# A change to a kernel

A Trainium2 kernel in Tile. Each change is traced through the code before it is run; then its result is given, and at the end why.

## The inputs

The reference program's inputs, by name, type and shape:

~~~text
L0_attn_x: float32 [16, 512, 256]
L0_attn_ln1_g: float32 [256]
L0_attn_ln1_b: float32 [256]
L0_attn_ln2_g: float32 [256]
L0_attn_ln2_b: float32 [256]
L0_attn_W_qkv: float32 [256, 768]
L0_attn_W_O: float32 [256, 256]
L0_attn_b_O: float32 [256]
L0_attn_W_ug: float32 [256, 384]
L0_attn_b_ug: float32 [384]
L0_attn_B_w: float32 [256, 128]
L0_attn_A: float32 [128]
L0_attn_C_w: float32 [128, 256]
L0_attn_mlp_W1: float32 [256, 1024]
L0_attn_mlp_b1: float32 [1024]
L0_attn_mlp_W2: float32 [1024, 256]
L0_attn_mlp_b2: float32 [256]
L0_ffn_gate_w: float32 [256, 8]
L0_ffn_dense_1_w: float32 [8, 1024, 256]
L0_ffn_dense_1_b: float32 [8, 1024]
L0_ffn_dense_2_w: float32 [8, 256, 512]
L0_ffn_dense_2_b: float32 [8, 256]
L0_c: float32 [16, 256]
L0_wmod: float32 [256, 1536]
~~~

## The kernel

This version passes the check below. Lines that stand in the diff are not repeated here, as marked.

~~~python
from contextlib import ExitStack
import concourse.bass as bass
import concourse.tile as tile
from concourse import mybir
# ... lines 5 to 10 stand in the diff
PSUM = bass.MemoryType.PSUM
DRAM = bass.MemoryType.DRAM
P = 128
D = 256
KC = D // P
HEADS = 16
DH = D // HEADS
WIN = 64
S_DIM = 128
SEQ = 512
NT = SEQ // P
NWIN = SEQ // WIN
MLP = 4 * D
NE = 8
FF = 512
FC = FF // P
LIMIT = 9.0
# ... lines 28 to 33 stand in the diff
    tc: tile.TileContext,
    x,
    cT,
    wmod,
    cols,
    rows,
    a_col,
    wqkv,
    wo,
    wub,
    wg,
    wc,
    mw1,
    mw2,
    b1,
    gate_w,
    e_w1,
    e_b1,
    e_w2,
    e_b2,
    out,
):
    nc = tc.nc
    NB = x.shape[0]
    const = ctx.enter_context(tc.tile_pool(name="const", bufs=1))
    dram = ctx.enter_context(tc.tile_pool(name="dram", bufs=1, space=DRAM))
    ident = const.tile([P, P], F32, name="ident")
# ... lines 61 to 69 stand in the diff
        cT_sb = mp.tile([P, KC, NB], F32, name="cT_sb")
        nc.sync.dma_start(out=cT_sb, in_=cT)
        wm = mp.tile([P, KC, 6 * D], F32, name="wm")
        nc.sync.dma_start(out=wm, in_=wmod)
        sg = mp.tile([P, KC, NB], F32, name="sg")
        nc.scalar.activation(sg, cT_sb, AF.Sigmoid)
        sc = mp.tile([P, KC, NB], F32, name="sc")
        nc.vector.tensor_mul(sc, cT_sb, sg)
        mod = mp.tile([NB, 6, D], F32, name="mod")
        for i in range(3):
            pm = mps.tile([NB, 2, D], F32, tag="pm", bufs=2, name=f"pm{i}")
            for k in range(KC):
                nc.tensor.matmul(
                    pm.rearrange("n a d -> n (a d)"),
                    sc[:, k, :],
                    wm[:, k, i * 2 * D : (i + 1) * 2 * D],
                    start=(k == 0),
# ... lines 87 to 112 stand in the diff
        for t in range(NT):
            nc.vector.bn_stats(st[:, t, :], src[:, t, :])
            nc.vector.bn_aggr(mv[:, t, :], st[:, t, :])
        rs = pool.tile([P, NT], F32, tag="rs", name=f"rs_{tag}")
        nc.scalar.activation(rs, mv[:, :, 1], AF.Sqrt, bias=eps)
        nc.vector.reciprocal(rs, rs)
        return mv, rs
    def normalize(dst, src, mv, rs):
        for t in range(NT):
            nc.vector.tensor_scalar(
# ... lines 123 to 134 stand in the diff
        wqkv_sb = load(wqkv, "wqkv_sb")
        wub_sb = load(wub, "wub_sb")
        a_sb = load(a_col, "a_sb")
        wg_sb = load(wg, "wg_sb")
        wo_sb = load(wo, "wo_sb")
        wc_sb = load(wc, "wc_sb")
# ... lines 141 to 155 stand in the diff
            nc.gpsimd.affine_select(
                out=m, in_=m, compare_op=ALU.is_gt, fill=NEG, base=0,
                pattern=[[1, 2 * WIN]], channel_multiplier=-1,
            )
            nc.gpsimd.affine_select(
# ... lines 161 to 170 stand in the diff
            pattern=[[-DH, P // DH]], channel_multiplier=1,
        )
        nc.gpsimd.affine_select(
# ... lines 174 to 180 stand in the diff
        def to_features(src, dst, scale_i, off, b):
            for k in range(KC):
                pt = ps.tile([P, SEQ], F32, tag="mm", name=f"pt_{scale_i}_{b}_{k}")
                for t in range(NT):
                    nc.tensor.transpose(
                        pt[:, t * P : (t + 1) * P], src[:, t, k * P : (k + 1) * P], ident
                    )
                nc.scalar.activation(
                    dst[:, k, off : off + SEQ],
                    pt,
                    AF.Identity,
                    bias=cols_sb[:, scale_i + 1, k : k + 1],
                    scale=cols_sb[:, scale_i, k : k + 1],
                )
        def front(b):
# ... lines 196 to 213 stand in the diff
                pq = ps.tile([P, SEQ], F32, tag="mm", name=f"pq_{b}_{c}")
                for k in range(KC):
                    nc.tensor.matmul(
                        pq, wqkv_sb[:, k, c * P : (c + 1) * P], xnT[:, k, WIN:],
                        start=(k == 0), stop=(k == KC - 1),
                    )
                if c < KC:
                    nc.vector.tensor_scalar_mul(q[:, 0, c, :], pq, par[:, 0:1])
# ... lines 222 to 228 stand in the diff
                    for k in range(KC):
                        nc.tensor.matmul(
                            pv[:, i, :],
                            xnT[:, k, (n + i) * WIN : (n + i + 2) * WIN],
                            wqkv_sb[:, k, 2 * D : 3 * D],
                            start=(k == 0), stop=(k == KC - 1),
                        )
                if n % 4:
                    nc.vector.tensor_copy(v[:, n : n + 2, :], pv)
                else:
                    nc.scalar.copy(v[:, n : n + 2, :], pv)
            pd = ps.tile([P, SEQ], F32, tag="mm", name=f"pd_{b}")
            for k in range(KC):
                nc.tensor.matmul(
                    pd, wd_sb[:, k, :], xnT[:, k, WIN:], start=(k == 0), stop=(k == KC - 1)
                )
            dr = sb.tile([P, SEQ], F32, tag="dr", bufs=1, name=f"dr_{b}")
            nc.scalar.activation(dr, pd, AF.Identity, bias=cols_sb[:, 4, 0:1])
            t["s"] = s = sb.tile([P, SEQ], F32, tag="s", name=f"s_{b}")
            nc.vector.tensor_tensor_scan(s, a_bc, dr, 0.0, ALU.mult, ALU.add)
            t["g"] = g = sb.tile([P, NT, D], F32, tag="g", name=f"g_{b}")
            for tt in range(0, NT, 2):
                pg = ps.tile([P, 2, D], F32, tag="mm", name=f"pg_{b}_{tt}")
                for i in range(2):
                    for k in range(KC):
                        nc.tensor.matmul(
                            pg[:, i, :],
                            xnT[:, k, WIN + (tt + i) * P : WIN + (tt + i + 1) * P],
                            wg_sb[:, k, :],
                            start=(k == 0), stop=(k == KC - 1),
                        )
                nc.vector.tensor_add(
                    g[:, tt : tt + 2, :], pg, row_sb[:, 0, :].unsqueeze(1).to_broadcast([P, 2, D])
                )
            nc.scalar.activation(g, g, AF.Sigmoid)
            return t
        def scores(b, t, qt, j):
            q, kT = t["q"], t["k"]
            rs = slice(32 * j, 32 * j + 32)
            sc = ps.tile([P, 4, 2 * WIN], F32, tag="sc", name=f"sc_{b}_{qt}_{j}")
            for c in range(KC):
                for e in range(2):
                    for half in range(2):
                        n = 2 * qt + half
                        nc.tensor.matmul(
                            sc[half * WIN : (half + 1) * WIN, 2 * c + e, :],
                            q[rs, e, c, n * WIN : (n + 1) * WIN],
                            kT[rs, c, n * WIN : (n + 2) * WIN],
                            start=True, stop=True,
                        )
            sm = sb.tile([P, 4, 2 * WIN], F32, tag="sm", bufs=3, name=f"sm_{b}_{qt}_{j}")
            mk = mask0 if qt == 0 else mask
            nc.vector.tensor_add(sm, sc, mk.unsqueeze(1).to_broadcast([P, 4, 2 * WIN]))
            nm = small.tile([P, 4], F32, tag="nm", name=f"nm_{b}_{qt}_{j}")
            nc.vector.tensor_reduce(out=nm, in_=sm, axis=AX.X, op=ALU.max, negate=True)
            return sm, nm
        def attend(b, t, qt, j, sm, nm, sums, po):
            for i in range(4):
                hd = (i // 2) * (HEADS // KC) + 2 * j + i % 2
                nc.scalar.activation(
                    sm[:, i, :], sm[:, i, :], AF.Exp, bias=nm[:, i : i + 1],
                    accum_out=sums[:, hd : hd + 1],
                )
            pp = ps.tile([P, 4, P], F32, tag="pp", name=f"pp_{b}_{qt}_{j}")
            for i in range(4):
                nc.tensor.transpose(pp[:, i, :], sm[:, i, :], ident)
            pT = sb.tile([P, 4, P], F32, tag="pT", bufs=3, name=f"pT_{b}_{qt}_{j}")
            if j % 2:
                nc.scalar.copy(pT, pp)
            else:
                nc.vector.tensor_copy(pT, pp)
            for i in range(4):
                hd = (i // 2) * (HEADS // KC) + 2 * j + i % 2
                for half in range(2):
                    nc.tensor.matmul(
                        po[half * WIN : (half + 1) * WIN, hd * DH : (hd + 1) * DH],
                        pT[:, i, half * WIN : (half + 1) * WIN],
                        t["v"][:, 2 * qt + half, hd * DH : (hd + 1) * DH],
                        start=True, stop=True,
                    )
        def attention(b, t):
            x2 = t["x2"] = sb.tile([P, NT, D], F32, tag="x2", name=f"x2_{b}")
            units = [(qt, j) for qt in range(NT) for j in range(4)]
            ahead = {0: scores(b, t, *units[0])}
            for u, (qt, j) in enumerate(units):
                if u + 1 < len(units):
                    ahead[u + 1] = scores(b, t, *units[u + 1])
                if j == 0:
                    sums = small.tile([P, HEADS], F32, tag="sums", name=f"sums_{b}_{qt}")
                    po = ps.tile([P, D], F32, tag="po", bufs=1, name=f"po_{b}_{qt}")
                attend(b, t, qt, j, *ahead.pop(u), sums, po)
                if j == 3:
                    mix(b, t, qt, sums, po, x2)
        def mix(b, t, qt, sums, po, x2):
            nc.vector.reciprocal(sums, sums)
            o = sb.tile([P, D], F32, tag="o", name=f"o_{b}_{qt}")
            nc.vector.tensor_mul(
                o.rearrange("p (h e) -> p h e", e=DH),
                po.rearrange("p (h e) -> p h e", e=DH),
                sums.unsqueeze(2).to_broadcast([P, HEADS, DH]),
            )
            pt = ps.tile([P, KC, P], F32, tag="pp", name=f"pot_{b}_{qt}")
            for c in range(KC):
                nc.tensor.transpose(pt[:, c, :], o[:, c * P : (c + 1) * P], ident)
            oT = sb.tile([P, KC, P], F32, tag="oT", name=f"oT_{b}_{qt}")
            nc.scalar.copy(oT, pt)
            pa = ps.tile([P, 2, D], F32, tag="pa", bufs=1, name=f"pa_{b}_{qt}")
            st = t["s"][:, qt * P : (qt + 1) * P]
            for c in range(KC):
                nc.tensor.matmul(pa[:, 0, :], oT[:, c, :], wo_sb[:, c, :], start=(c == 0), stop=False)
            nc.tensor.matmul(pa[:, 0, :], st, wcn_sb, start=False, stop=True)
            nc.tensor.matmul(pa[:, 1, :], st, wc_sb, start=True, stop=True)
            d = sb.tile([P, D], F32, tag="d", name=f"d_{b}_{qt}")
            nc.vector.tensor_add(d, pa[:, 0, :], row_sb[:, 1, :])
            nc.vector.tensor_mul(d, d, t["g"][:, qt, :])
            nc.vector.tensor_add(d, d, pa[:, 1, :])
            nc.gpsimd.tensor_add(x2[:, qt, :], d, t["h"][:, qt, :])
        def back(b, t):
            x2, mr = t["x2"], t["rows"]
            xn = sb.tile([P, NT, D], F32, tag="xn", bufs=1, name=f"xn2_{b}")
            normalize(xn, x2, *mean_rstd(small, x2, f"c{b}"))
            hT = sb.tile([P, KC, SEQ], F32, tag="hT", bufs=1, name=f"hT_{b}")
            to_features(xn, hT, 2, 0, b)
            nc.gpsimd.tensor_add(x2, x2, row_sb[:, 2, :].unsqueeze(1).to_broadcast([P, NT, D]))
            m = sb.tile([P, MLP // P, SEQ], F32, tag="m", bufs=1, name=f"m_{b}")
            for f in range(MLP // P):
                pm = ps.tile([P, SEQ], F32, tag="mm", name=f"pmlp_{b}_{f}")
                for k in range(KC):
                    nc.tensor.matmul(
                        pm, mw1_sb[:, k, f * P : (f + 1) * P], hT[:, k, :],
                        start=(k == 0), stop=(k == KC - 1),
                    )
                nc.scalar.activation(m[:, f, :], pm, AF.Gelu, bias=b1_sb[:, f : f + 1])
            for tt in range(0, NT, 2):
                py = ps.tile([P, 2, D], F32, tag="mm", name=f"py_{b}_{tt}")
                for i in range(2):
                    for f in range(MLP // P):
                        nc.tensor.matmul(
                            py[:, i, :],
                            m[:, f, (tt + i) * P : (tt + i + 1) * P],
                            mw2_sb[:, f, :],
                            start=(f == 0), stop=(f == MLP // P - 1),
                        )
# ... lines 372 to 406 stand in the diff
            oh = small.tile([P, NT, NE], F32, tag="oh", name=f"oh_{tag}")
            nc.vector.tensor_tensor(oh, lg, mx.unsqueeze(2).to_broadcast([P, NT, NE]), ALU.is_equal)
            nc.vector.tensor_mul(oh, oh, rev)
            first = small.tile([P, NT], F32, tag="first", name=f"first_{tag}")
# ... lines 411 to 439 stand in the diff
            nc.vector.tensor_copy(lg, pg)
            m1, oh1 = one_hot(lg, f"{b}_0")
# ... lines 442 to 526 stand in the diff
    import concourse.bacc as bacc
    from concourse.bass_utils import run_bass_kernel_spmd
    a = {k: np.asarray(v) for k, v in inputs.items()}
    def at(name):
        return a["L0_attn_" + name]
    def ff(name):
        return a["L0_ffn_" + name]
    def chunked(m):
        return m.reshape(-1, P, *m.shape[1:]).swapaxes(0, 1)
    x = at("x")
    col = np.stack(
        [chunked(at(n)) for n in ("ln1_g", "ln1_b", "ln2_g", "ln2_b")]
        + [np.stack([at("b_ug")[:S_DIM], at("b_ug")[:S_DIM]], 1)],
        1,
    )
    args = {
        "x": x,
        "cT": chunked(a["L0_c"].T),
        "wmod": chunked(a["L0_wmod"]),
        "cols": col,
        "rows": np.stack([at("b_ug")[S_DIM:], at("b_O"), at("mlp_b2")]),
        "a_col": at("A")[:, None],
        "wqkv": chunked(at("W_qkv")),
        "wo": chunked(at("W_O")),
        "wub": np.stack([chunked(at("W_ug")[:, :S_DIM]), chunked(at("B_w"))], 1),
        "wg": chunked(at("W_ug")[:, S_DIM:]),
        "wc": at("C_w"),
        "mw1": chunked(at("mlp_W1")),
        "mw2": chunked(at("mlp_W2")),
        "b1": chunked(at("mlp_b1")),
        "gate_w": chunked(ff("gate_w")),
        "e_w1": ff("dense_1_w").reshape(NE, FF, 2, KC, P).transpose(0, 4, 3, 2, 1),
        "e_b1": ff("dense_1_b").reshape(NE, FC, P, 2).transpose(2, 0, 3, 1),
        "e_w2": ff("dense_2_w").reshape(NE, D, FC, P).transpose(0, 3, 2, 1),
        "e_b2": ff("dense_2_b"),
    }
    args = {k: np.ascontiguousarray(v) for k, v in args.items()}
    nc = bacc.Bacc("TRN2", target_bir_lowering=False, num_devices=1)
    aps = [
        nc.dram_tensor(f"in_{k}", v.shape, mybir.dt.from_np(v.dtype), kind="ExternalInput").ap()
        for k, v in args.items()
    ]
    out = nc.dram_tensor("out_0", x.shape, F32, kind="ExternalOutput").ap()
    with tile.TileContext(nc) as tc:
        block_kernel(tc, *aps, out)
    r = run_bass_kernel_spmd(nc, [{f"in_{k}": v for k, v in args.items()}], core_ids=[0])
    return r.results[0]["out_0"]
~~~

## The check

Each version is built for the chip and then run in the instruction-level simulator with its race detector on. The run must end, and the outputs must be finite and agree with the reference within bounds. A version can fail by a data race, a semaphore race, a deadlock, NaN or inf, wrong values, a read of memory that it has not written, or a refusal by the build. The simulator fills memory that was never written with NaN and refuses most reads of bytes that still belong to an earlier tile. Tile gives a tile its slot at its first write; tiles of one tag take their slots in the order in which the code first writes them, while other ready work may be reordered; a deadlock over slots is found when the kernel is built.

## Change 1, to the kernel above

~~~diff
--- before.py
+++ after.py
@@ -5,6 +5,7 @@
 from concourse._compat import with_exitstack
 from concourse.masks import make_identity
 F32 = mybir.dt.float32
+I32 = mybir.dt.int32
 AF = mybir.ActivationFunctionType
 ALU = mybir.AluOpType
 AX = mybir.AxisListType
@@ -28,6 +29,13 @@
 ALPHA = 1.702
 EPS = 1e-5
 NEG = -1.0e30
+TS = 256
+TS_LOG = 8
+TOKENS = 16 * SEQ
+NTOK = TOKENS // P
+CAP = TS + TOKENS
+NTILE = (2 * TOKENS + NE * (TS - 1)) // TS
+NROW = NE * CAP + (NE + 1) * TS
 @with_exitstack
 def block_kernel(
     ctx: ExitStack,
@@ -61,9 +69,58 @@
     make_identity(nc, ident)
     eps = const.tile([P, 1], F32, name="eps")
     nc.vector.memset(eps, EPS)
-    modT = const.tile([P, 2, KC, NB], F32, name="modT")
-    mod_d = dram.tile([NB, 4, D], F32, name="mod_d")
-    mid_d = [dram.tile([P, NT, D], F32, name=f"mid_d{b}") for b in range(NB)]
+    mod_d = dram.tile([NB, 6, D], F32, name="mod_d")
+    h_d = dram.tile([TOKENS, 2 * D], F32, name="h_d")
+    place_d = dram.tile([NROW, 2], F32, name="place_d")
+    out_rows = out.rearrange("b s d -> (b s) d")
+    w = ctx.enter_context(tc.tile_pool(name="w", bufs=1))
+    wexp = ctx.enter_context(tc.tile_pool(name="wexp", bufs=2))
+    with tc.tile_pool(name="zero", bufs=1) as zp:
+        zero = zp.tile([P, NE * CAP * 2 // P], F32, name="zero")
+        nc.vector.memset(zero, 0.0)
+        nc.sync.dma_start(
+            out=place_d[: NE * CAP, :].rearrange("(p r) c -> p (r c)", p=P), in_=zero
+        )
+        idle = zp.tile([P, NE + 1, 2, 2], F32, name="idle")
+        nc.vector.memset(idle, 0.0)
+        nc.gpsimd.iota(
+            idle[:, :, :, 0], pattern=[[0, NE + 1], [1, 2]], base=0, channel_multiplier=2,
+            allow_small_or_imprecise_dtypes=True,
+        )
+        nc.sync.dma_start(
+            out=place_d[NE * CAP :, :].rearrange("(q p h) c -> p q h c", p=P, h=2), in_=idle
+        )
+    ones = w.tile([P, P], F32, name="ones")
+    nc.vector.memset(ones, 1.0)
+    one8 = w.tile([P, NE], F32, name="one8")
+    nc.vector.memset(one8, 1.0)
+    lower = w.tile([P, P], F32, name="lower")
+    nc.gpsimd.memset(lower, 1.0)
+    nc.gpsimd.affine_select(
+        out=lower, in_=lower, compare_op=ALU.is_gt, fill=0.0, base=0,
+        pattern=[[1, P]], channel_multiplier=-1,
+    )
+    tok0 = w.tile([P, NTOK], F32, name="tok0")
+    nc.gpsimd.iota(
+        tok0, pattern=[[P, NTOK]], base=0, channel_multiplier=1,
+        allow_small_or_imprecise_dtypes=True,
+    )
+    jcol = w.tile([P, NTILE], F32, name="jcol")
+    nc.gpsimd.iota(
+        jcol, pattern=[[1, NTILE]], base=0, channel_multiplier=0,
+        allow_small_or_imprecise_dtypes=True,
+    )
+    rev = w.tile([P, NT, NE], F32, name="rev")
+    first_place = w.tile([P, NT, NE], F32, name="first_place")
+    for e in range(NE):
+        nc.gpsimd.memset(rev[:, :, e], float(NE - e))
+        nc.gpsimd.memset(first_place[:, :, e], float(e * CAP + TS))
+    seen = w.tile([P, NE], F32, name="seen")
+    nc.gpsimd.memset(seen, 0.0)
+    gate_sb = w.tile([P, KC, NE], F32, name="gate_sb")
+    nc.sync.dma_start(out=gate_sb, in_=gate_w)
+    eb2 = w.tile([NE, D], F32, name="eb2")
+    nc.sync.dma_start(out=eb2, in_=e_b2)
     with tc.tile_pool(name="mod", bufs=1) as mp, tc.tile_pool(
         name="mod_ps", bufs=1, space=PSUM
     ) as mps:
@@ -87,26 +144,19 @@
                     stop=(k == KC - 1),
                 )
             nc.vector.tensor_copy(mod[:, 2 * i : 2 * i + 2, :], pm)
-        m4 = mp.tile([NB, 4, D], F32, name="m4")
-        nc.vector.tensor_copy(m4[:, 0, :], mod[:, 0, :])
-        nc.vector.tensor_scalar_add(m4[:, 1, :], mod[:, 1, :], 1.0)
-        for dst, src in ((2, 2), (3, 5)):
-            mag = mp.tile([NB, D], F32, tag="mag", bufs=2, name=f"mag{dst}")
+        m6 = mp.tile([NB, 6, D], F32, name="m6")
+        for dst, src in ((0, 0), (3, 3)):
+            nc.vector.tensor_copy(m6[:, dst, :], mod[:, src, :])
+            nc.vector.tensor_scalar_add(m6[:, dst + 1, :], mod[:, src + 1, :], 1.0)
+        for src in (2, 5):
+            mag = mp.tile([NB, D], F32, tag="mag", bufs=2, name=f"mag{src}")
             nc.scalar.activation(mag, mod[:, src, :], AF.Abs)
             nc.vector.tensor_scalar_max(mag, mag, 0.25)
-            sgn = mp.tile([NB, D], F32, tag="sgn", bufs=2, name=f"sgn{dst}")
+            sgn = mp.tile([NB, D], F32, tag="sgn", bufs=2, name=f"sgn{src}")
             nc.vector.tensor_scalar(sgn, mod[:, src, :], 0.0, 2.0, ALU.is_ge, ALU.mult)
             nc.vector.tensor_scalar_add(sgn, sgn, -1.0)
-            nc.vector.tensor_mul(m4[:, dst, :], sgn, mag)
-        nc.sync.dma_start(out=mod_d, in_=m4)
-        pt = mps.tile([P, 2, KC, NB], F32, tag="ptm", name="ptm")
-        for i in range(2):
-            for k in range(KC):
-                nc.tensor.transpose(
-                    pt[:, i, k, :], mod[:, 3 + i, k * P : (k + 1) * P], ident[:NB, :NB]
-                )
-        nc.vector.tensor_copy(modT[:, 0], pt[:, 0])
-        nc.vector.tensor_scalar_add(modT[:, 1], pt[:, 1], 1.0)
+            nc.vector.tensor_mul(m6[:, src, :], sgn, mag)
+        nc.sync.dma_start(out=mod_d, in_=m6)
     def mean_rstd(pool, src, tag):
         st = pool.tile([P, NT, nc.vector.BN_STATS_DIM], F32, tag="st", name=f"st_{tag}")
         mv = pool.tile([P, NT, nc.vector.BN_AGGR_DIM], F32, tag="mv", name=f"mv_{tag}")
@@ -123,12 +173,12 @@
                 dst[:, t, :], src[:, t, :], mv[:, t, 0:1], rs[:, t : t + 1], ALU.subtract, ALU.mult
             )
     with ExitStack() as p1:
-        w = p1.enter_context(tc.tile_pool(name="w1", bufs=1))
+        w1p = p1.enter_context(tc.tile_pool(name="w1", bufs=1))
         sb = p1.enter_context(tc.tile_pool(name="sb1", bufs=2))
-        small = p1.enter_context(tc.tile_pool(name="small1", bufs=4))
+        small = p1.enter_context(tc.tile_pool(name="small1", bufs=3))
         ps = p1.enter_context(tc.tile_pool(name="ps1", bufs=2, space=PSUM))
         def load(ap, name):
-            t = w.tile(list(ap.shape), F32, name=name)
+            t = w1p.tile(list(ap.shape), F32, name=name)
             nc.sync.dma_start(out=t, in_=ap)
             return t
         cols_sb = load(cols, "cols_sb")
@@ -141,15 +191,15 @@
         b1_sb = load(b1, "b1_sb")
         mw1_sb = load(mw1, "mw1_sb")
         mw2_sb = load(mw2, "mw2_sb")
-        row_sb = w.tile([P, 3, D], F32, name="row_sb")
+        row_sb = w1p.tile([P, 3, D], F32, name="row_sb")
         nc.sync.dma_start(out=row_sb, in_=rows.partition_broadcast(P))
-        wcn_sb = w.tile([P, D], F32, name="wcn_sb")
+        wcn_sb = w1p.tile([P, D], F32, name="wcn_sb")
         nc.scalar.mul(wcn_sb, wc_sb, -1.0)
-        wd_sb = w.tile([P, KC, S_DIM], F32, name="wd_sb")
+        wd_sb = w1p.tile([P, KC, S_DIM], F32, name="wd_sb")
         nc.vector.tensor_add(wd_sb, wub_sb[:, 0], wub_sb[:, 1])
-        a_bc = w.tile([P, SEQ], F32, name="a_bc")
+        a_bc = w1p.tile([P, SEQ], F32, name="a_bc")
         nc.vector.tensor_copy(a_bc, a_sb.to_broadcast([P, SEQ]))
-        mask = w.tile([P, 2 * WIN], F32, name="mask")
+        mask = w1p.tile([P, 2 * WIN], F32, name="mask")
         nc.gpsimd.memset(mask, 0.0)
         for half in range(2):
             m = mask[half * WIN : (half + 1) * WIN, :]
@@ -161,10 +211,10 @@
                 out=m, in_=m, compare_op=ALU.is_ge, fill=NEG, base=WIN,
                 pattern=[[-1, 2 * WIN]], channel_multiplier=1,
             )
-        mask0 = w.tile([P, 2 * WIN], F32, name="mask0")
+        mask0 = w1p.tile([P, 2 * WIN], F32, name="mask0")
         nc.gpsimd.tensor_copy(mask0, mask)
         nc.gpsimd.memset(mask0[0:WIN, 0:WIN], NEG)
-        blk = w.tile([P, P // DH], F32, name="blk")
+        blk = w1p.tile([P, P // DH], F32, name="blk")
         nc.gpsimd.memset(blk, DH**-0.5)
         nc.gpsimd.affine_select(
             out=blk, in_=blk, compare_op=ALU.is_ge, fill=0.0, base=0,
@@ -174,7 +224,7 @@
             out=blk, in_=blk, compare_op=ALU.is_ge, fill=0.0, base=DH - 1,
             pattern=[[DH, P // DH]], channel_multiplier=-1,
         )
-        par = w.tile([P, 2], F32, name="par")
+        par = w1p.tile([P, 2], F32, name="par")
         nc.vector.tensor_reduce(
             out=par, in_=blk.rearrange("p (a b) -> p b a", b=2), axis=AX.X, op=ALU.add
         )
@@ -196,18 +246,18 @@
             t = {}
             t["x"] = x_sb = sb.tile([P, NT, D], F32, tag="x", name=f"x_{b}")
             nc.sync.dma_start(out=x_sb, in_=x[b].rearrange("(t p) d -> p t d", p=P))
-            t["rows"] = mr = sb.tile([P, 3, D], F32, tag="mr", name=f"mr_{b}")
-            nc.sync.dma_start(out=mr, in_=mod_d[b, 0:3, :].partition_broadcast(P))
+            t["rows"] = mr = sb.tile([P, 6, D], F32, tag="mr", name=f"mr_{b}")
+            nc.sync.dma_start(out=mr, in_=mod_d[b].partition_broadcast(P))
             t["h"] = h = sb.tile([P, NT, D], F32, tag="h", name=f"h_{b}")
             normalize(h, x_sb, *mean_rstd(small, x_sb, f"a{b}"))
             nc.gpsimd.tensor_mul(h, h, mr[:, 1, :].unsqueeze(1).to_broadcast([P, NT, D]))
             nc.gpsimd.tensor_add(h, h, mr[:, 0, :].unsqueeze(1).to_broadcast([P, NT, D]))
             xn = sb.tile([P, NT, D], F32, tag="xn", bufs=1, name=f"xn_{b}")
             normalize(xn, h, *mean_rstd(small, h, f"b{b}"))
-            t["xnT"] = xnT = sb.tile([P, KC, WIN + SEQ], F32, tag="xnT", name=f"xnT_{b}")
+            t["xnT"] = xnT = sb.tile([P, KC, WIN + SEQ], F32, tag="xnT", bufs=1, name=f"xnT_{b}")
             nc.gpsimd.memset(xnT[:, :, 0:WIN], 0.0)
             to_features(xn, xnT, 0, WIN, b)
-            t["q"] = q = sb.tile([P, 2, KC, SEQ], F32, tag="q", name=f"q_{b}")
+            t["q"] = q = sb.tile([P, 2, KC, SEQ], F32, tag="q", bufs=1, name=f"q_{b}")
             t["k"] = kT = sb.tile([P, KC, WIN + SEQ], F32, tag="k", name=f"k_{b}")
             nc.gpsimd.memset(kT[:, :, 0:WIN], 0.0)
             for c in range(2 * KC):
@@ -222,7 +272,7 @@
                     nc.scalar.activation(q[:, 1, c, :], pq, AF.Identity, scale=par[:, 1:2])
                 else:
                     nc.scalar.copy(kT[:, c - KC, WIN:], pq)
-            t["v"] = v = sb.tile([P, NWIN, D], F32, tag="v", name=f"v_{b}")
+            t["v"] = v = sb.tile([P, NWIN, D], F32, tag="v", bufs=1, name=f"v_{b}")
             for n in range(0, NWIN, 2):
                 pv = ps.tile([P, 2, D], F32, tag="mm", name=f"pv_{b}_{n}")
                 for i in range(2):
@@ -372,35 +422,6 @@
                 nc.vector.tensor_add(x2[:, tt : tt + 2, :], py, x2[:, tt : tt + 2, :])
             nc.gpsimd.tensor_mul(x2, x2, mr[:, 2, :].unsqueeze(1).to_broadcast([P, NT, D]))
             nc.gpsimd.tensor_add(x2, x2, t["x"])
-            nc.gpsimd.dma_start(out=mid_d[b], in_=x2)
-        cur = front(0)
-        for b in range(NB):
-            attention(b, cur)
-            nxt = front(b + 1) if b + 1 < NB else None
-            back(b, cur)
-            cur = nxt
-    with ExitStack() as p2:
-        w = p2.enter_context(tc.tile_pool(name="w2", bufs=1))
-        sb = p2.enter_context(tc.tile_pool(name="sb2", bufs=2))
-        small = p2.enter_context(tc.tile_pool(name="small2", bufs=4))
-        ps = p2.enter_context(tc.tile_pool(name="ps2", bufs=1, space=PSUM))
-        gate_sb = w.tile([P, KC, NE], F32, name="gate_sb")
-        nc.sync.dma_start(out=gate_sb, in_=gate_w)
-        eb1 = w.tile([P, NE, 2, FC], F32, name="eb1")
-        nc.sync.dma_start(out=eb1, in_=e_b1)
-        eb2 = w.tile([NE, D], F32, name="eb2")
-        nc.sync.dma_start(out=eb2, in_=e_b2)
-        rev = w.tile([P, NT, NE], F32, name="rev")
-        for e in range(NE):
-            nc.gpsimd.memset(rev[:, :, e], float(NE - e))
-        ew1, ew2 = [], []
-        def load_expert(e):
-            w1 = w.tile([P, KC, 2, FF], F32, name=f"ew1_{e}")
-            nc.sync.dma_start(out=w1, in_=e_w1[e])
-            w2 = w.tile([P, FC, D], F32, name=f"ew2_{e}")
-            nc.sync.dma_start(out=w2, in_=e_w2[e])
-            ew1.append(w1)
-            ew2.append(w2)
         def one_hot(lg, tag):
             mx = small.tile([P, NT], F32, tag="mx", name=f"mx_{tag}")
             nc.vector.tensor_reduce(out=mx, in_=lg, axis=AX.X, op=ALU.max)
@@ -411,29 +432,52 @@
             nc.vector.tensor_reduce(out=first, in_=oh, axis=AX.X, op=ALU.max)
             nc.vector.tensor_tensor(oh, oh, first.unsqueeze(2).to_broadcast([P, NT, NE]), ALU.is_equal)
             return mx, oh
-        def route(b):
-            y = sb.tile([P, NT, D], F32, tag="y", name=f"y_{b}")
-            nc.sync.dma_start(out=y, in_=mid_d[b])
-            gb = sb.tile([P, D], F32, tag="gb", name=f"gb_{b}")
-            nc.sync.dma_start(out=gb, in_=mod_d[b, 3, :].partition_broadcast(P))
-            yn = sb.tile([P, NT, D], F32, tag="yn", bufs=1, name=f"yn_{b}")
-            normalize(yn, y, *mean_rstd(small, y, f"d{b}"))
-            hT = sb.tile([P, KC, SEQ], F32, tag="hT2", name=f"hT2_{b}")
+        def others(pl, both, pr):
+            far = float(NROW)
+            nr = small.tile([P, NT, NE], F32, tag="nr", bufs=1, name="nr")
+            nc.vector.tensor_sub(nr, tok0[:, :NT].unsqueeze(2).to_broadcast([P, NT, NE]), pr)
+            over = small.tile([P, NT, NE], F32, tag="over", bufs=1, name="over")
+            nc.vector.tensor_single_scalar(over, nr, float(TS), ALU.is_ge)
+            nc.vector.tensor_max(over, over, both)
+            nc.vector.tensor_add(nr, nr, first_place)
+            nc.vector.scalar_tensor_tensor(nr, over, far, nr, ALU.mult, ALU.add)
+            ni = small.tile([P, NT, NE], I32, tag="ni", bufs=1, name="ni")
+            nc.vector.tensor_scalar_add(ni, nr, -float(TS))
+            none = small.tile([P, NT, 2], F32, tag="none", bufs=1, name="none")
+            nc.gpsimd.memset(none, 0.0)
+            nc.gpsimd.tensor_copy(none[:, :, 0], tok0[:, :NT])
+            for e in range(NE):
+                for i in range(NT):
+                    nc.gpsimd.indirect_dma_start(
+                        out=place_d,
+                        out_offset=bass.IndirectOffsetOnAxis(ap=ni[:, i, e : e + 1], axis=0),
+                        in_=none[:, i, :], in_offset=None,
+                        bounds_check=NROW - 1, oob_is_err=False,
+                    )
+        def route(b, t):
+            x2, mr = t["x2"], t["rows"]
+            hn = sb.tile([P, NT, D], F32, tag="xn", bufs=1, name=f"hn_{b}")
+            normalize(hn, x2, *mean_rstd(small, x2, f"d{b}"))
+            nc.gpsimd.tensor_mul(hn, hn, mr[:, 4, :].unsqueeze(1).to_broadcast([P, NT, D]))
+            nc.gpsimd.tensor_add(hn, hn, mr[:, 3, :].unsqueeze(1).to_broadcast([P, NT, D]))
+            mine = h_d[b * SEQ : (b + 1) * SEQ, :].rearrange("(t p) d -> p t d", p=P)
+            nc.sync.dma_start(out=mine[:, :, :D], in_=hn)
+            nc.sync.dma_start(
+                out=mine[:, :, D:], in_=mr[:, 5, :].unsqueeze(1).to_broadcast([P, NT, D])
+            )
+            hT = sb.tile([P, KC, SEQ], F32, tag="hT", bufs=1, name=f"hTg_{b}")
             for k in range(KC):
-                pt = ps.tile([P, SEQ], F32, tag="aux", name=f"pt2_{b}_{k}")
-                for t in range(NT):
+                pt = ps.tile([P, SEQ], F32, tag="mm", name=f"ptg_{b}_{k}")
+                for i in range(NT):
                     nc.tensor.transpose(
-                        pt[:, t * P : (t + 1) * P], yn[:, t, k * P : (k + 1) * P], ident
-                    )
-                nc.scalar.activation(
-                    hT[:, k, :], pt, AF.Identity,
-                    bias=modT[:, 0, k, b : b + 1], scale=modT[:, 1, k, b : b + 1],
-                )
-            pg = ps.tile([P, NT, NE], F32, tag="aux", name=f"pgate_{b}")
-            for t in range(NT):
+                        pt[:, i * P : (i + 1) * P], hn[:, i, k * P : (k + 1) * P], ident
+                    )
+                nc.scalar.copy(hT[:, k, :], pt)
+            pg = ps.tile([P, NT, NE], F32, tag="mm", name=f"pgate_{b}")
+            for i in range(NT):
                 for k in range(KC):
                     nc.tensor.matmul(
-                        pg[:, t, :], hT[:, k, t * P : (t + 1) * P], gate_sb[:, k, :],
+                        pg[:, i, :], hT[:, k, i * P : (i + 1) * P], gate_sb[:, k, :],
                         start=(k == 0), stop=(k == KC - 1),
                     )
             lg = small.tile([P, NT, NE], F32, tag="lg", name=f"lg_{b}")
@@ -442,85 +486,203 @@
             rest = small.tile([P, NT, NE], F32, tag="rest", name=f"rest_{b}")
             nc.vector.scalar_tensor_tensor(rest, oh1, NEG, lg, ALU.mult, ALU.add)
             m2, oh2 = one_hot(rest, f"{b}_1")
-            r2 = small.tile([P, NT], F32, tag="r2", name=f"r2_{b}")
-            nc.vector.tensor_sub(r2, m2, m1)
-            nc.scalar.activation(r2, r2, AF.Exp)
-            r1 = small.tile([P, NT], F32, tag="r1", name=f"r1_{b}")
-            nc.vector.tensor_scalar_add(r1, r2, 1.0)
-            nc.vector.reciprocal(r1, r1)
-            nc.vector.tensor_mul(r2, r2, r1)
+            pl = small.tile([P, 2, NT, 2], F32, tag="pl", name=f"pl_{b}")
+            r1, r2 = pl[:, 0, :, 1], pl[:, 1, :, 1]
+            dl = small.tile([P, NT], F32, tag="dl", name=f"dl_{b}")
+            nc.vector.tensor_sub(dl, m2, m1)
+            nc.scalar.activation(dl, dl, AF.Exp)
+            den = small.tile([P, NT], F32, tag="den", name=f"den_{b}")
+            nc.vector.tensor_scalar_add(den, dl, 1.0)
+            nc.vector.reciprocal(r1, den)
+            nc.vector.tensor_mul(r2, dl, r1)
+            for c in range(2):
+                nc.gpsimd.tensor_copy(pl[:, c, :, 0], tok0[:, b * NT : (b + 1) * NT])
+            both = small.tile([P, NT, NE], F32, tag="both", name=f"both_{b}")
+            nc.vector.tensor_add(both, oh1, oh2)
+            ahead = small.tile([P, NT, NE], F32, tag="ahead", name=f"ahead_{b}")
+            nc.gpsimd.tensor_copy(ahead[:, 0, :], seen)
+            for i in range(1, NT):
+                nc.gpsimd.tensor_add(ahead[:, i, :], ahead[:, i - 1, :], both[:, i - 1, :])
+            nc.gpsimd.tensor_add(seen, ahead[:, NT - 1, :], both[:, NT - 1, :])
+            pr = ps.tile([P, NT, NE], F32, tag="mm", name=f"prank_{b}")
+            nc.tensor.matmul(pr, lower, both, start=True, stop=False)
+            nc.tensor.matmul(pr, ones, ahead, start=False, stop=True)
+            at = small.tile([P, NT, NE], F32, tag="at", name=f"at_{b}")
+            nc.vector.tensor_add(at, pr, first_place)
+            slot = small.tile([P, 2, NT], I32, tag="slot", name=f"slot_{b}")
+            for c, oh in ((0, oh1), (1, oh2)):
+                pick = small.tile([P, NT, NE], F32, tag="pick", name=f"pick_{b}_{c}")
+                nc.vector.tensor_mul(pick, at, oh)
+                sf = small.tile([P, NT], F32, tag="sf", name=f"sf_{b}_{c}")
+                nc.vector.tensor_reduce(out=sf, in_=pick, axis=AX.X, op=ALU.add)
+                nc.vector.tensor_copy(slot[:, c, :], sf)
+            for c in range(2):
+                for i in range(NT):
+                    nc.gpsimd.indirect_dma_start(
+                        out=place_d,
+                        out_offset=bass.IndirectOffsetOnAxis(ap=slot[:, c, i : i + 1], axis=0),
+                        in_=pl[:, c, i, :], in_offset=None,
+                    )
+            if b == 0:
+                others(pl, both, pr)
             wt = small.tile([P, NT, NE], F32, tag="wt", name=f"wt_{b}")
             nc.vector.tensor_mul(wt, oh1, r1.unsqueeze(2).to_broadcast([P, NT, NE]))
             nc.vector.tensor_mul(oh2, oh2, r2.unsqueeze(2).to_broadcast([P, NT, NE]))
             nc.vector.tensor_add(wt, wt, oh2)
-            pw = ps.tile([NE, NT, P], F32, tag="aux", name=f"pw_{b}")
-            for t in range(NT):
-                nc.tensor.transpose(pw[:, t, :], wt[:, t, :], ident)
-            wT = sb.tile([NE, NT, P], F32, tag="wT", name=f"wT_{b}")
+            pw = ps.tile([NE, NT, P], F32, tag="mm", name=f"pw_{b}")
+            for i in range(NT):
+                nc.tensor.transpose(pw[:, i, :], wt[:, i, :], ident)
+            wT = sb.tile([NE, NT, P], F32, tag="wT", bufs=1, name=f"wT_{b}")
             nc.vector.tensor_copy(wT, pw)
-            acc = sb.tile([P, NT, D], F32, tag="acc", name=f"acc_{b}")
             for tt in range(0, NT, 2):
-                pb = ps.tile([P, 2, D], F32, tag="py", bufs=2, name=f"pb_{b}_{tt}")
+                pb = ps.tile([P, 2, D], F32, tag="mm", name=f"pb_{b}_{tt}")
                 for i in range(2):
                     nc.tensor.matmul(pb[:, i, :], wT[:, tt + i, :], eb2, start=True, stop=True)
-                nc.vector.tensor_copy(acc[:, tt : tt + 2, :], pb)
-            return y, gb, hT, wt, acc
-        def hidden(b, e, hT):
-            act = sb.tile([P, FC, SEQ], F32, tag="act", name=f"act_{b}_{e}")
-            for f in range(FC):
-                pair = []
-                for s in range(2):
-                    pgv = ps.tile([P, SEQ], F32, tag="pgv", bufs=5, name=f"pgv_{b}_{e}_{f}_{s}")
-                    for k in range(KC):
-                        nc.tensor.matmul(
-                            pgv, ew1[e][:, k, s, f * P : (f + 1) * P], hT[:, k, :],
-                            start=(k == 0), stop=(k == KC - 1),
+                bias = sb.tile([P, 2, D], F32, tag="bias", bufs=1, name=f"bias_{b}_{tt}")
+                nc.vector.tensor_mul(bias, pb, mr[:, 5, :].unsqueeze(1).to_broadcast([P, 2, D]))
+                nc.gpsimd.tensor_add(x2[:, tt : tt + 2, :], x2[:, tt : tt + 2, :], bias)
+            nc.sync.dma_start(out=out[b].rearrange("(t p) d -> p t d", p=P), in_=x2)
+        cur = front(0)
+        for b in range(NB):
+            attention(b, cur)
+            nxt = front(b + 1) if b + 1 < NB else None
+            back(b, cur)
+            route(b, cur)
+            cur = nxt
+    with ExitStack() as p2:
+        sb = p2.enter_context(tc.tile_pool(name="sb2", bufs=2))
+        ps = p2.enter_context(tc.tile_pool(name="ps2", bufs=1, space=PSUM))
+        pc = ps.tile([P, NE], F32, tag="aux", bufs=2, name="pc")
+        nc.tensor.matmul(pc, ones, seen, start=True, stop=True)
+        cnt = w.tile([P, NE], I32, name="cnt")
+        nc.vector.tensor_scalar_add(cnt, pc, float(TS - 1))
+        nc.vector.tensor_single_scalar(cnt, cnt, TS_LOG, ALU.arith_shift_right)
+        nt = w.tile([P, NE], F32, name="nt")
+        nc.vector.tensor_copy(nt, cnt)
+        upto = w.tile([P, NE], F32, name="upto")
+        nc.vector.tensor_tensor_scan(upto, one8, nt, 0.0, ALU.mult, ALU.add)
+        past = w.tile([P, NTILE, NE], F32, name="past")
+        nc.vector.tensor_tensor(
+            past,
+            upto.unsqueeze(1).to_broadcast([P, NTILE, NE]),
+            jcol.unsqueeze(2).to_broadcast([P, NTILE, NE]),
+            ALU.is_le,
+        )
+        ej = w.tile([P, NTILE], F32, name="ej")
+        nc.vector.tensor_reduce(out=ej, in_=past, axis=AX.X, op=ALU.add)
+        eji = w.tile([P, NTILE], I32, name="eji")
+        nc.vector.tensor_scalar_min(eji, ej, float(NE - 1))
+        adv = w.tile([P, NE], F32, name="adv")
+        nc.vector.tensor_scalar(adv, nt, -float(TS), float(CAP), ALU.mult, ALU.add)
+        hop = w.tile([P, NTILE, NE], F32, name="hop")
+        nc.vector.tensor_mul(hop, past, adv.unsqueeze(1).to_broadcast([P, NTILE, NE]))
+        rowj = w.tile([P, NTILE], F32, name="rowj")
+        nc.vector.tensor_reduce(out=rowj, in_=hop, axis=AX.X, op=ALU.add)
+        rowi = w.tile([P, NTILE], I32, name="rowi")
+        nc.vector.scalar_tensor_tensor(rowi, jcol, float(TS), rowj, ALU.mult, ALU.add)
+        last_fetch = []
+        def fetch(j):
+            with ExitStack() as order:
+                if last_fetch:
+                    order.enter_context(tc.issue_after(last_fetch[0].ins))
+                e = nc.sync.value_load(eji[0:1, j : j + 1], min_val=0, max_val=NE - 1)
+                r = nc.sync.value_load(rowi[0:1, j : j + 1], min_val=0, max_val=NROW - 2 * TS)
+            mt = sb.tile([P, 2, 2, 2], F32, tag="mt", bufs=3, name=f"mt_{j}")
+            nc.sync.dma_start(
+                out=mt,
+                in_=place_d[bass.ds(r, 2 * TS), :].rearrange("(q p h) c -> p q h c", p=P, h=2),
+            )
+            before, mt = mt[:, 0], mt[:, 1]
+            w1 = wexp.tile([P, KC, 2, FF], F32, tag="w1", name=f"we1_{j}")
+            nc.sync.dma_start(
+                out=w1, in_=e_w1[bass.ds(e, 1)].rearrange("o p c s f -> (o p) c s f")
+            )
+            w2 = wexp.tile([P, FC, D], F32, tag="w2", name=f"we2_{j}")
+            nc.sync.dma_start(out=w2, in_=e_w2[bass.ds(e, 1)].rearrange("o p f d -> (o p) f d"))
+            b1 = sb.tile([P, 2, FC], F32, tag="b1", bufs=3, name=f"be1_{j}")
+            last_fetch[:] = [nc.sync.dma_start(out=b1, in_=e_b1[:, bass.ds(e, 1)].rearrange("p o s f -> p (o s) f"))]
+            nc.gpsimd.tensor_scalar_add(b1[:, 1, :], b1[:, 1, :], 1.0)
+            gi = sb.tile([P, 2], I32, tag="gi", bufs=3, name=f"gi_{j}")
+            nc.gpsimd.tensor_copy(gi, mt[:, :, 0])
+            real = sb.tile([P, 2], F32, tag="real", bufs=3, name=f"real_{j}")
+            nc.gpsimd.tensor_single_scalar(real, mt[:, :, 1], 0.0, ALU.is_gt)
+            so = sb.tile([P, 2], F32, tag="so", bufs=3, name=f"so_{j}")
+            nc.gpsimd.tensor_sub(so, mt[:, :, 0], before[:, :, 0])
+            nc.gpsimd.tensor_mul(so, so, real)
+            si = sb.tile([P, 2], I32, tag="si", bufs=3, name=f"si_{j}")
+            nc.gpsimd.tensor_add(si, so, before[:, :, 0])
+            rows = []
+            for h in range(2):
+                hr = sb.tile([P, 2 * D], F32, tag=f"hr{h}", bufs=3, name=f"hr_{j}_{h}")
+                nc.gpsimd.indirect_dma_start(
+                    out=hr, out_offset=None, in_=h_d,
+                    in_offset=bass.IndirectOffsetOnAxis(ap=gi[:, h : h + 1], axis=0),
+                )
+                rows.append(hr)
+            return mt, w1, b1, w2, si, rows
+        def hidden(j, w1, b1, rows):
+            pt = ps.tile([P, KC, TS], F32, tag="aux", bufs=2, name=f"ptt_{j}")
+            for h in range(2):
+                for k in range(KC):
+                    nc.tensor.transpose(
+                        pt[:, k, h * P : (h + 1) * P], rows[h][:, k * P : (k + 1) * P], ident
+                    )
+            hT = sb.tile([P, KC, TS], F32, tag="hT2", name=f"hT2_{j}")
+            nc.scalar.copy(hT, pt)
+            act = sb.tile([P, FC, TS], F32, tag="act", name=f"act_{j}")
+            for ff in range(0, FC, 2):
+                g = sb.tile([P, 2, TS], F32, tag="g2", name=f"g2_{j}_{ff}")
+                v = sb.tile([P, 2, TS], F32, tag="v2", name=f"v2_{j}_{ff}")
+                for s, dst in ((0, g), (1, v)):
+                    pgv = ps.tile([P, 2, TS], F32, tag="pgv", bufs=4, name=f"pgv_{j}_{ff}_{s}")
+                    for i in range(2):
+                        f = ff + i
+                        for k in range(KC):
+                            nc.tensor.matmul(
+                                pgv[:, i, :], w1[:, k, s, f * P : (f + 1) * P], hT[:, k, :],
+                                start=(k == 0), stop=(k == KC - 1),
+                            )
+                    for i in range(2):
+                        f = ff + i
+                        nc.vector.tensor_scalar(
+                            dst[:, i, :], pgv[:, i, :], b1[:, s, f : f + 1], LIMIT + s,
+                            ALU.add, ALU.min,
                         )
-                    pair.append(pgv)
-                g = sb.tile([P, SEQ], F32, tag="g2", bufs=3, name=f"g2_{b}_{e}_{f}")
-                nc.vector.tensor_scalar(g, pair[0], eb1[:, e, 0, f : f + 1], LIMIT, ALU.add, ALU.min)
-                sg = sb.tile([P, SEQ], F32, tag="sg2", bufs=3, name=f"sg2_{b}_{e}_{f}")
+                sg = sb.tile([P, 2, TS], F32, tag="sg2", name=f"sg2_{j}_{ff}")
                 nc.scalar.activation(sg, g, AF.Sigmoid, scale=ALPHA)
-                v = sb.tile([P, SEQ], F32, tag="v2", bufs=3, name=f"v2_{b}_{e}_{f}")
-                nc.vector.tensor_scalar(v, pair[1], eb1[:, e, 1, f : f + 1], LIMIT, ALU.add, ALU.min)
-                nc.vector.tensor_scalar(v, v, -LIMIT, 1.0, ALU.max, ALU.add)
-                nc.gpsimd.tensor_mul(g, g, sg)
-                nc.vector.tensor_mul(act[:, f, :], g, v)
+                nc.gpsimd.tensor_mul(sg, sg, g)
+                nc.vector.scalar_tensor_tensor(
+                    act[:, ff : ff + 2, :], v, 1.0 - LIMIT, sg, ALU.max, ALU.mult
+                )
             return act
-        def combine(b, e, act, wt, acc):
-            for tt in range(0, NT, 2):
-                py = ps.tile([P, 2, D], F32, tag="py", bufs=2, name=f"pye_{b}_{e}_{tt}")
-                for i in range(2):
-                    for f in range(FC):
-                        nc.tensor.matmul(
-                            py[:, i, :], act[:, f, (tt + i) * P : (tt + i + 1) * P], ew2[e][:, f, :],
-                            start=(f == 0), stop=(f == FC - 1),
-                        )
-                for i in range(2):
-                    nc.vector.scalar_tensor_tensor(
-                        acc[:, tt + i, :], py[:, i, :], wt[:, tt + i, e : e + 1],
-                        acc[:, tt + i, :], ALU.mult, ALU.add,
-                    )
-        def finish(b, y, gb, acc):
-            nc.gpsimd.tensor_mul(acc, acc, gb.unsqueeze(1).to_broadcast([P, NT, D]))
-            nc.gpsimd.tensor_add(acc, acc, y)
-            nc.gpsimd.dma_start(out=out[b].rearrange("(t p) d -> p t d", p=P), in_=acc)
-        nxt = route(0)
+        def combine(j, act, mt, w2, si, rows):
+            py = ps.tile([P, 2, D], F32, tag="py", bufs=2, name=f"pye_{j}")
+            for h in range(2):
+                for f in range(FC):
+                    nc.tensor.matmul(
+                        py[:, h, :], act[:, f, h * P : (h + 1) * P], w2[:, f, :],
+                        start=(f == 0), stop=(f == FC - 1),
+                    )
+            for h in range(2):
+                y = sb.tile([P, D], F32, tag=f"y{h}", name=f"y_{j}_{h}")
+                nc.vector.scalar_tensor_tensor(
+                    y, py[:, h, :], mt[:, h, 1:2], rows[h][:, D:], ALU.mult, ALU.mult
+                )
+                nc.gpsimd.indirect_dma_start(
+                    out=out_rows,
+                    out_offset=bass.IndirectOffsetOnAxis(ap=si[:, h : h + 1], axis=0),
+                    in_=y, in_offset=None, compute_op=ALU.add,
+                )
+        nxt = fetch(0)
         late = None
-        for b in range(NB):
-            y, gb, hT, wt, acc = nxt
-            for e in range(NE):
-                if b == 0:
-                    load_expert(e)
-                act = hidden(b, e, hT)
-                if late is not None:
-                    late()
-                if e == NE // 2 and b + 1 < NB:
-                    nxt = route(b + 1)
-                def late(b=b, e=e, act=act, y=y, gb=gb, wt=wt, acc=acc):
-                    combine(b, e, act, wt, acc)
-                    if e == NE - 1:
-                        finish(b, y, gb, acc)
+        for j in range(NTILE):
+            mt, w1, b1, w2, si, rows = nxt
+            nxt = fetch(j + 1) if j + 1 < NTILE else None
+            act = hidden(j, w1, b1, rows)
+            if late is not None:
+                late()
+            def late(j=j, act=act, mt=mt, w2=w2, si=si, rows=rows):
+                combine(j, act, mt, w2, si, rows)
         late()
 def kernel(**inputs):
     import numpy as np
~~~

### Trace

1. The hunks, in order.
   - Constants: I32, TS=256, TOKENS=8192, NTOK=64, CAP=8448, NTILE=(16384+2040)//256=71, NROW=67584+2304=69888.
   - Setup: DRAM tiles `mod_d` (6 rows), `h_d`, `place_d`; pools `w`, `wexp`, `zero`; masks, iotas, `seen`, `gate_sb`, `eb2`.
   - Modulation: `m6` replaces `m4` and `modT`.
   - Phase 1: pool renamed `w1p`; `small` at 3 bufs; `xnT`, `q`, `v` at one buf; `mr` six rows.
   - `mid_d` and old phase 2 removed; `others` and `route` added to phase 1.
   - Phase 2: counts to tile table, then `fetch`, `hidden`, `combine` over 71 tiles with register-indexed and indirect DMA.

2. Modulation rows. `for dst, src in ((0, 0), (3, 3))` writes rows 0, 1, 3, 4, with 1 and 4 raised by 1.0; the second loop writes 2 and 5. All six are written before `mod_d` is stored. `back` still reads row 2 as its gate, and `route` multiplies by row 4 and adds row 3, which is the old `modT` affine. Values agree.

3. Are ranks right? `lower` keeps 1 where j−p>0, so `matmul(pr, lower, both)` at output row m sums k<m. `ones` with `ahead` adds totals of earlier token blocks. `ahead[:, 0]` copies `seen` before `seen` is rewritten from block 3. Thus `at` = e·8448+256+rank, unique per expert and token. Counts reach at most 8192, filling exactly one region. `tok0[:, b*NT+i]` is (4b+i)·128+p, matching `h_d`'s `(t p)` rows.

4. Tile table by hand. Let T be the sum of ceil(count/256); it lies in 64..71. For expert e, `rowi` = e·CAP+(local tile)·256. `fetch` reads 512 rows: `before` is the preceding 256 rows and `mt` the tile's own. For j=70 and T=64, row = 67584+6·256 and the read ends at block 8 of the nine idle blocks. The bound `NROW - 2 * TS` admits block 7. Expert 8 is clamped by `tensor_scalar_min(eji, ej, 7)`. In range.

5. Is `place_d` fully written? The zero tile covers 67584·2 values as 128·1056 floats; idle covers the other 2304 rows with tokens 2p+h and weight 0. No unwritten row remains for a gather or register-indexed read. Padding tokens are zero, so `gi` is legal.

6. Duplicate indices in the accumulating scatter? The Trainium skill's DMA page says a repeated row in one accumulate keeps one addend. `si` is mt's token where `real`, else `before`'s token at the same position. The preceding full tile of the same expert holds tokens disjoint from this one. For a first tile, `others` places tokens of batch 0 not routed to e; nr≥256 or routed gets NROW added and is dropped by `bounds_check`. A shortage of 256 unrouted tokens matters only when the expert's total count is below 256, which makes it data-dependent and remote. Idle tiles use 0..255, distinct.

7. `pr` lifetime: `others` reads `pr` before `pw` and `pb` are first written. Tag mm has two slots: pg, pr, then pw takes pg's, the first pb takes pr's after its readers. No circular need.

8. SBUF in phase 1. `wexp`: 2·(8192+4096)=24576. `w`: about 8.2 KB. `w1p`: about 38.0 KB. `sb1`: x 8192, mr 12288, h 8192, xn 4096, xnT 4608, q 8192, k 9216, v 8192, dr 2048, s 4096, g 8192, sm and pT 12288, x2 8192, o/oT/d 6144, hT 4096, m 16384, wT and bias 4096: 128512. small: about 5 KB. The sum is near 205000 bytes against roughly 212992 usable, so over 5 KiB spare. PSUM: 2+2+2+1+1=8 banks, and later aux 2+pgv 4+py 2=8.

9. One-buffer tags. `q`, `v`, `xnT` of b+1 are written in `front(b+1)`, emitted after `attention(b)`, their last reader. `xn` and `hT` pass front→back→route, each finished first. No wait on a later tile.

10. Deadlock in phase 2? `w2` has two slots, and `fetch(j+1)` precedes `combine(j-1)` in the code. So w2(j+1) waits for combine(j-1)'s matmuls. If b1(j+1) sits behind it on SP, Pool's `b1` add waits, and Pool's `sg` product of hidden(j) waits too if it is queued behind that add. PE: hidden(j) needs four pgv slots, freed by DVE's reads for j−1; those precede. Then combine(j−1) needs act(j−1), already made, and a py slot from j−3. PE therefore reaches the release without the DVE or Pool work of hidden(j). The chain ends. Trip j=1 needs w2(2) after combine(0): the same. At j=70 there is no fetch.

11. Three-slot tags: hr, mt, si for j−1, j, j+1 live together; slot of j−2 was freed by combine(j−2) in the previous trip. act has two: act(j) follows combine(j−2). `issue_after` only chains register loads behind the previous fetch's DMA.

12. Arithmetic: v = min(pgv+b+1, 10), then max with −8, equals clip(x,−9,9)+1. `py * mt weight * rows[:, D:]` applies mod row 5, and the bias gets the same row in `route`. Names `w1`, `b1`, `rows` are rebound only after their loads.

13. Engine legality: Pool ops touch SBUF only; VectorE ops with PSUM have one PSUM input (such as `pr`, `pb`, `py`, `pc`). The shift acts on an int32 tile after an exact conversion. The accumulate is issued from gpsimd, as the skill's DMA table requires.

14. Ordering on `out`: `nc.sync.dma_start(out=out[b]...)` in `route`, then accumulates from gpsimd over all rows, successive tiles touching equal rows. The skill's DMA page says a write landing inside another's read-modify-write is lost, so semaphores are needed. `out` is a kernel tensor, not a pool tile; `out_rows` is a view of that same tensor. Overlapping accesses recorded by tensor get waits from Tile; the printed code shows no wait of its own. This stays the largest uncertainty. `place_d` and `h_d` are pool tiles, so their scatters, register-indexed reads and gathers are recorded accesses.

15. Weighing: indexing, space, slots and values close. The riskiest new access is the accumulate into `out_rows` after the `out[b]` stores; both name tensor `out`, whose overlapping accesses Tile is expected to order. The forecast is a pass, with a race on `out` as the chief alternative.

Verdict before the run: it passes the check (chance of passing: 66 in 100).

### Result

The version was refused by the build.

~~~text
AssertionError: tensor_tensor on nc.gpsimd: an integer add needs in0, in1 and out of one dtype, got dt.float32, dt.float32 and dt.int32 (neuron-cc: NCC_EBIR028 "Integer TensorTensor operation add requires matching dtypes for all operands"); convert first, or use nc.vector.tensor_tensor
  line 733, in kernel: block_kernel(tc, *aps, out)
  line 676, in block_kernel: nxt = fetch(0)
  line 613, in fetch: nc.gpsimd.tensor_add(si, so, before[:, :, 0])
~~~

## Trying a fix

The build refuses `nc.gpsimd.tensor_add(si, so, before[:, :, 0])` in `fetch`, reached first from `nxt = fetch(0)`. The message names in0, in1 and out as float32, float32 and int32. `so` and `before`, a view of `mt`, are F32 tiles, while `si` is allocated as I32, so this Pool tensor-tensor add also asks for a conversion. The change introduced that line. A repair has to do the add in one dtype and convert afterwards. Adding in place into `so` and copying to `si` does so, as `gi` is made by `nc.gpsimd.tensor_copy` from F32. It needs no new tile and stays on Pool. The other printed Pool tensor-tensor operations write F32 tiles; the I32 results `ni`, `slot`, `cnt`, `eji` and `rowi` come from VectorE, so none shares the slip.

~~~diff
--- before.py
+++ after.py
@@ -611,5 +611,6 @@
             nc.gpsimd.tensor_mul(so, so, real)
             si = sb.tile([P, 2], I32, tag="si", bufs=3, name=f"si_{j}")
-            nc.gpsimd.tensor_add(si, so, before[:, :, 0])
+            nc.gpsimd.tensor_add(so, so, before[:, :, 0])
+            nc.gpsimd.tensor_copy(si, so)
             rows = []
             for h in range(2):
~~~

The add now has three F32 operands and the copy alone converts. Token numbers stay below 8192, so every value is exact, and `si` receives the same indices. Both instructions keep the same partitions, and no slot or space total changes. The refusal came while the first tile was being traced, so slot deadlocks, SBUF space in the first phase, and the ordering of accumulates on `out` are still untested. Those hidden faults are the main risk; a pass is somewhat likelier. Chance of passing: 66 in 100.

The patched version passed the check.

The pass confirms that the mixed-dtype add was the fault, and that no second fault stops the check; the patched version was not run on a chip. The patch cures the fault for the check: the sum is formed in fp32 and converted afterwards. It gives up nothing of the change, at the cost of one more Pool instruction per tile. The try says that a repair has to add in one dtype and convert afterwards, which is too strict: the message also allows a conversion first, or `nc.vector.tensor_tensor` in place of the Pool add. No run tried either.

## Why change 1 failed

The rule comes from the message. The Trainium skill's GPSIMD page gives its background: a Pool add whose inputs and output share one 32-bit integer dtype is exact and wrapping, while the ordinary elementwise path computes in fp32. Before the change, the printed Pool adds, such as those into `x2`, worked on F32 tiles throughout, so the rule was never reached.

On a chip. The build refuses this version, so no program exists and nothing reaches a chip.

The trace in hindsight. Step 13 went wrong. It checked Pool operands by memory and PSUM inputs only: "Pool ops touch SBUF only". It never set out the dtypes in `fetch`. Step 6 reasoned about the value of `si` without looking at the instruction that forms it.

The printed code showed the odd case: `si` alone took int32 values from a Pool add of two fp32 tensors. Set beside the GPSIMD page's condition of one integer dtype for both inputs and the output, that line deserved a stop.

In step 8, `w` is understated: its printed tiles add to 8780 bytes, not about 8.2 KB, which leaves the conclusion alone. Step 6 calls the shortage of unrouted tokens remote, but it cannot matter: fewer than 256 unrouted tokens among batch 0's 512 means that more than 256 are routed to the expert, so its first tile is full. Step 9 is loose: `attention` does not read `xnT`, whose last reader is `front(b)` itself, and `front` writes no `hT`; its conclusion stands. The race on `out` ranked in step 15 did not show: the patch does not touch those stores and accumulates, and the patched version has them with no race reported.

To carry over. When a change adds a GpSimd add of two tensors, write down the dtypes of both inputs and the output: the build refuses an integer add unless all three are one dtype, and an int32 output from fp32 inputs counts as one. Add in one dtype and convert before or after, or use the VectorE form that the message names.
